# A change to a kernel

A Trainium2 kernel in raw Bass. Each change is traced through the code before it is run; then its result is given, and at the end why.

## The inputs

From the reference program:

~~~python
kernel_name = 'mk_perceiver_d2_seqx_r4_2e2080'
~~~

The reference program's inputs, by name, type and shape:

~~~text
x: float32 [1, 256, 512]
ctx_2048: float32 [1, 4096, 512]
L0_xattn_Wq: float32 [512, 512]
L0_xattn_Wk: float32 [512, 512]
L0_xattn_Wv: float32 [512, 512]
L0_attn_Wq: float32 [512, 512]
L0_attn_bq: float32 [512]
L0_attn_Bq: float32 [16, 512]
L0_attn_Aq: float32 [512, 16]
L0_attn_Wk: float32 [512, 512]
L0_attn_bk: float32 [512]
L0_attn_Bk: float32 [16, 512]
L0_attn_Ak: float32 [512, 16]
L0_attn_Wv: float32 [512, 512]
L0_attn_bv: float32 [512]
L0_attn_Bv: float32 [16, 512]
L0_attn_Av: float32 [512, 16]
L0_attn_Wo: float32 [512, 512]
L0_attn_bo: float32 [512]
L0_attn_Bo: float32 [16, 512]
L0_attn_Ao: float32 [512, 16]
L0_ffn_gate_w: float32 [16, 512]
L0_ffn_w_gate: float32 [16, 512, 352]
L0_ffn_w_up: float32 [16, 512, 352]
L0_ffn_w_down: float32 [16, 352, 512]
L0_ffn_ws_gate: float32 [512, 704]
L0_ffn_ws_up: float32 [512, 704]
L0_ffn_ws_down: float32 [704, 512]
L1_xattn_wq: float32 [512, 512]
L1_xattn_bq: float32 [512]
L1_xattn_wkv: float32 [1024, 512]
L1_xattn_bkv: float32 [1024]
L1_xattn_wp: float32 [512, 512]
L1_xattn_bp: float32 [512]
L1_attn_wq: float32 [512, 512]
L1_attn_wk: float32 [512, 128]
L1_attn_wv: float32 [512, 128]
L1_attn_wo: float32 [512, 512]
L1_ffn_wg: float32 [32, 512]
L1_ffn_w1: float32 [32, 512, 192]
L1_ffn_v1: float32 [32, 512, 192]
L1_ffn_w2: float32 [32, 192, 512]
~~~

## The kernel

This version passes the check below. Parts that the changes do not touch are left out, as marked.

~~~python
from contextlib import ExitStack
import concourse.bass as bass
import numpy as np
from concourse import mybir
F32 = mybir.dt.float32
F32R = mybir.dt.float32r
F16 = mybir.dt.float16
BF16 = mybir.dt.bfloat16
I32 = mybir.dt.int32
ALU = mybir.AluOpType
ACT = mybir.ActivationFunctionType
AX = mybir.AxisListType.X
P = 128
D = 512
NC = D // P
L = 256
NT = L // P
M = 4096
MT = M // P
# ... lines 20 to 23 left out
def stage_setup(nc, ctx, A):
# ... lines 25 to 27 left out
    g.xnT = ctx.enter_context(nc.sbuf_tensor("x_norm_T", [P, NC, L], F32))
    g.ident = ctx.enter_context(nc.sbuf_tensor("ident", [P, P], F32))
    g.ident16 = ctx.enter_context(nc.sbuf_tensor("ident16", [P, P], F16))
    g.ones = ctx.enter_context(nc.sbuf_tensor("ones", [P, P], F32))
    g.zeros = ctx.enter_context(nc.sbuf_tensor("zeros", [P, 512], BF16))
    g.neg_half = ctx.enter_context(nc.sbuf_tensor("neg_half", [P, 64], F32))
    g.psum = ctx.enter_context(nc.psum_tensor("psum", [P, 8, 512], F32))
    g.bank = [g.psum[:, i, :] for i in range(8)]
    g.norms = 0
    g.step, g.var_ready, g.rstd_ready, g.normed, g.turned = (
        ctx.enter_context(nc.semaphore("norm_" + n)) for n in ("step", "var_ready", "rstd_ready", "normed", "turned"))
    loaded = ctx.enter_context(nc.semaphore("x_loaded"))
    cleared = ctx.enter_context(nc.semaphore("ident_cleared"))
    made = ctx.enter_context(nc.semaphore("ident_made"))
    with nc.semaphore("first_of_stages") as first:
        g.stage_semaphores = range(first.num, 256)
    with nc.Block() as block:
        @block.sync
        def _(sp):
            sp.dma_start(g.x[:, :, :], A["x"]).then_inc(loaded, 16)
            sp.wait_ge(loaded, 16)
        @block.gpsimd
        def _(pool):
# ... lines 51 to 55 left out
            pool.affine_select(out=g.ident[:, :], in_=g.ident[:, :], compare_op=ALU.not_equal, fill=1.0,
                               base=0, pattern=[[-1, P]], channel_multiplier=1).then_inc(made, 1)
# ... lines 58 to 70 left out
            def _(sp):
                if i:
                    sp.sem_clear(g.stage_semaphores)
                prefetch(sp)
# ... lines 75 to 90 left out
            def _(pool):
                pool.wait_ge(g.var_ready, i + 1)
                pool.tensor_tensor(rstd[:, :], veps[:, :], g.neg_half[:, 0:NT], ALU.pow).then_inc(g.rstd_ready, 1)
            @block.tensor
            def _(pe):
                pe.wait_ge(g.normed, NT * (i + 1))
                for c in range(NC):
                    for t in range(NT):
                        last = pe.transpose(g.bank[c // 2][:, (c % 2) * L + t * P:(c % 2) * L + (t + 1) * P],
                                            g.xn[:, t, c * P:(c + 1) * P], g.ident[:, :])
                    if c % 2:
                        last.then_inc(g.turned, 1)
            @block.scalar
            def _(act):
                act.wait_ge(g.turned, 2 * i + 2)
                act.activation(g.xnT[:, 2:4, :].rearrange("p c n -> p (c n)"), g.bank[1][:, :], ACT.Copy)
# ... lines 107 to 110 left out
        def _(sp):
            sp.dma_start(out, g.x[:, :, :]).then_inc(stored, 16)
            sp.wait_ge(stored, 16)
XH = 32
XHD = D // XH
# ... lines 116 to 118 left out
class WeightSplit:
    def __init__(self, nc, ctx, tag, src, raw, hi, lo):
        self.src, self.raw, self.hi, self.lo = src, raw, hi, lo
        self.loaded = [ctx.enter_context(nc.semaphore(f"{tag}loaded{c}")) for c in range(NC)]
# ... lines 123 to 149 left out
def stage_cross0(nc, g, A):
    with ExitStack() as ctx:
        def sb(name, shape, dt):
            return ctx.enter_context(nc.sbuf_tensor("x0_" + name, shape, dt))
        def sem(name):
            return ctx.enter_context(nc.semaphore("x0_" + name))
        HH, HP, HG = XH // 2, XH // 4, XH // 8
        HW = HH * XHD
        STEPS = 2 * MT
        SLOTS = 4
# ... lines 160 to 166 left out
        wq = sb("wq", [P, NC, D], F32)
        wq_loaded = sem("wq_loaded")
# ... lines 169 to 200 left out
        probs = sb("probs", [P, HG, 4 * L], F32)
# ... lines 202 to 204 left out
        (q_projected, q_squared, q_step, q_stacked, q_turned, q_placed, w_rounded, w_split) = (
            sem(n) for n in ("q_projected", "q_squared", "q_step", "q_stacked", "q_turned", "q_placed",
                             "w_rounded", "w_split"))
# ... lines 208 to 215 left out
        acc, s_bank, kv_bank, turn_bank = g.bank[0:2], g.bank[2:6], g.bank[6], g.bank[7]
# ... lines 217 to 228 left out
        with nc.Block() as block:
            @block.sync
            def _(sp):
                with sp.Fori(0, MT // SLOTS - 1) as i:
                    for u in range(SLOTS):
                        sp.wait_ge(ctx_split, 4 * i + u + 1)
                        load_context(sp, u, 4 * i + u + SLOTS)
                with sp.Fori(0, MT // SLOTS) as i:
                    for u in range(SLOTS):
                        sp.wait_ge(ctx_split, 4 * i + u + MT - SLOTS + 1)
                        load_context(sp, u, 4 * i + u)
            @block.gpsimd
            def _(pool):
                pool.memset(vals[:, :, :, XHD:XHD + 1], 1.0).then_inc(consts_ready, 1)
            @block.tensor
            def _(pe):
                def project(s, c, out, at):
                    a = [b[:, s, c * P:(c + 1) * P] for b in (ctx_hi, ctx_lo)]
                    w = [b[:, c, at:at + HW] for b in (w_hi, w_lo)]
                    return product3(pe, out, a, w, c == 0, c == NC - 1)
# ... lines 249 to 266 left out
                def score(n, s, half, grp):
                    pe.wait_ge(probs_ready, 4 * n + grp + 1)
                    for b in range(2):
                        for a in range(2):
                            rows = slice(64 * a, 64 * a + 64)
# ... lines 272 to 275 left out
                def weigh(n, s, grp):
                    pe.wait_ge(probs_ready, 4 * n + grp + 1 + 2)
                    for q in range(4):
                        at = (q % 2) * 2 * L + (q // 2) * L
                        last = pe.matmul(acc[grp // 2][32 * q:32 * q + XHD + 1, (grp % 2) * L:(grp % 2 + 1) * L],
                                         vals[:, s % 2, 4 * grp + q, :], probs[:, grp, at:at + L],
                                         start=False, stop=False, skip_group_check=True)
                    last.then_inc(pv_done, 1)
# ... lines 284 to 397 left out
            def _(dve):
# ... lines 399 to 418 left out
                def stack(n, s):
                    scale = rs[:, (s % 2) * HH:(s % 2 + 1) * HH].unsqueeze(2).to_broadcast([P, HH, XHD])
# ... lines 421 to 449 left out
                for t in range(NT):
                    scale = q_rs[:, t * XH:(t + 1) * XH].unsqueeze(2).to_broadcast([P, XH, XHD])
# ... lines 452 to 490 left out
            def _(act):
                for b in range(2):
                    act.activation(oT[:, 4 + 2 * b:6 + 2 * b, :].rearrange("p a n -> p (a n)"), acc[b],
                                   ACT.Copy).then_inc(oT_ready, 1)
            @block.tensor
            def _(pe):
                for i in range(2):
                    for t in range(NT):
                        for grp in range(4 * i, 4 * i + 4):
                            if i and t == 0 and grp % 2 == 0:
                                pe.wait_ge(oT_ready, grp // 2 - 1)
                            last = pe.transpose(g.bank[4 + 2 * t + i][:, (grp % 4) * P:(grp % 4 + 1) * P],
                                                oT[:, grp, t * P:(t + 1) * P], g.ident[:, :])
                        last.then_inc(oT_turned, 1)
# ... lines 505 to 520 left out
def attention_core(nc, g, tag, pairs, scale, q_of, k_of, pv_of, mask, outT):
    LAG, TAKE_LAG, S_BANKS, SLOTS = 4, 2, 4, 5
    items = pairs * NT
    with ExitStack() as ctx:
        def sb(name, shape, dt):
            return ctx.enter_context(nc.sbuf_tensor(tag + name, shape, dt))
        def sem(name):
            return ctx.enter_context(nc.semaphore(tag + name))
        masked = sb("masked", [P, SLOTS, 2, L], F32) if mask is not None else None
        probs = sb("probs", [P, SLOTS, 2, L], F32)
        probsT = sb("probsT", [P, 2, NT, 2, L], F32)
        peak = sb("peak", [P, items, 2], F32)
        shift = sb("shift", [P, items, 2], F32)
        total = sb("total", [P, items, 2], F32)
        inverse = sb("inverse", [P, items, 2], F32)
        (scores_ready, masked_ready, peak_ready, shift_ready, exps_ready, inverse_ready, probs_a_ready, probs_b_ready, turned,
         probsT_ready, pv_done) = (sem(n) for n in ("scores_ready", "masked_ready", "peak_ready", "shift_ready",
                                                    "exps_ready", "inverse_ready", "probs_a_ready", "probs_b_ready", "turned",
                                                    "probsT_ready", "pv_done"))
        with nc.Block() as block:
            @block.tensor
            def _(pe):
# ... lines 543 to 553 left out
                def values(p):
                    pe.wait_ge(probsT_ready, NT * p + NT)
                    for v, a, kt, o, start in pv_of(p):
                        last = pe.matmul(o, v, probsT[:, p % 2, kt, a, :], start=start, stop=True,
                                         skip_group_check=True)
# ... lines 559 to 614 left out
            def _(pool):
                for i in range(items):
                    pool.wait_ge(inverse_ready, i + 1)
                    pool.tensor_scalar(probs[:, i % SLOTS, 0, :], probs[:, i % SLOTS, 0, :],
                                       inverse[:, i, 0:1], None, ALU.mult).then_inc(probs_a_ready, 1)
            @block.scalar
            def _(act):
                def exps(i):
# ... lines 623 to 625 left out
                    for a in range(2):
                        s = (masked[:, i % SLOTS, a, :] if mask is not None
                             else g.bank[i % S_BANKS][:, a * L:(a + 1) * L])
                        act.activation(probs[:, i % SLOTS, a, :], s, ACT.Exp, bias=shift[:, i, a:a + 1],
                                       scale=scale, accum_out=total[:, i, a:a + 1]).then_inc(exps_ready, 1)
                def take(i):
                    p, t = i // 2, i % 2
                    act.wait_ge(turned, i + 1)
                    if p >= 2:
                        act.wait_ge(pv_done, p - 1)
                    act.activation(probsT[:, p % 2, :, :, t * P:(t + 1) * P],
                                   g.bank[4 + t][:, :].rearrange("p (k a n) -> p k a n", k=NT, a=2),
                                   ACT.Copy).then_inc(probsT_ready, 1)
# ... lines 639 to 643 left out
                act.wait_ge(pv_done, pairs)
                act.activation(outT[:, 2:4, :].rearrange("p c n -> p (c n)"), g.bank[7][:, :], ACT.Copy)
A_H, A_HD, RANK, LORA = 16, 32, 16, 0.5
def stage_attn0(nc, g, A):
    with ExitStack() as ctx:
        def sb(name, shape, dt):
            return ctx.enter_context(nc.sbuf_tensor("a0_" + name, shape, dt))
        def sem(name):
            return ctx.enter_context(nc.semaphore("a0_" + name))
# ... lines 653 to 657 left out
        qT = sb("qT", [P, NC, L], F32)
        k_pad = sb("k_pad", [P, A_H, L], F32)
        v = sb("v", [P, NT, D], F32)
        outT = sb("outT", [P, NC, L], F32)
        w_loaded = [sem("w_loaded_" + n) for n in names]
        down_loaded, up_loaded, low_made, low_cleared, pad_cleared, q_done, k_done, v_done, lowo_made = (
            sem(n) for n in ("down_loaded", "up_loaded", "low_made", "low_cleared", "pad_cleared", "q_done",
                             "k_done", "v_done", "lowo_made"))
        def prefetch(sp):
            sp.dma_start(down[:, :, :, :], A["a0_down"]).then_inc(down_loaded, 16)
            sp.dma_start(up[:, :, :], A["a0_up"]).then_inc(up_loaded, 16)
            for n in (1, 0, 2, 3):
                sp.dma_start(w[n][:, :, :], A["a0_w" + names[n] + "T"]).then_inc(w_loaded[n], 16)
        stage_layernorm(nc, g, "ln_a0_", prefetch)
        with nc.Block() as block:
            @block.gpsimd
            def _(pool):
                pool.memset(low[:, :, :], 1.0).then_inc(low_cleared, 1)
                pool.memset(k_pad[:, :, :], 0.0).then_inc(pad_cleared, 1)
            @block.tensor
            def _(pe):
# ... lines 679 to 686 left out
                for n in (1, 0):
# ... lines 688 to 693 left out
                    last.then_inc((q_done, k_done)[n], 1)
# ... lines 695 to 701 left out
                last.then_inc(v_done, 1)
            @block.vector
            def _(dve):
                dve.wait_ge(low_cleared, 1)
                dve.wait_ge(low_made, 1)
                for n in range(3):
                    dve.tensor_scalar(low[0:RANK, n, :], g.bank[n][0:RANK, 0:L], LORA, None,
                                      ALU.mult).then_inc(lowo_made, 1)
                dve.wait_ge(pad_cleared, 1)
                dve.wait_ge(k_done, 1)
# ... lines 712 to 717 left out
            def _(act):
                act.wait_ge(q_done, 1)
                for b in range(2):
                    act.activation(qT[:, 2 * b:2 * b + 2, :].rearrange("p c n -> p (c n)"), g.bank[4 + b][:, :],
                                   ACT.Copy)
                act.wait_ge(v_done, 1)
                for t in range(NT):
                    act.activation(v[:, t, :], g.bank[t][:, :], ACT.Copy)
        def pv_of(p):
            for kt in range(NT):
                for a in range(2):
                    h = 2 * p + a
                    m, j = h // 4, h % 4
                    yield (v[:, kt, h * A_HD:(h + 1) * A_HD], a, kt,
                           g.bank[6 + m // 2][32 * j:32 * j + 32, (m % 2) * L:(m % 2 + 1) * L], kt == 0)
        attention_core(nc, g, "a0c_", A_H // 2, A_HD ** -0.5,
                       lambda p, t: qT[:, p // 2, t * P:(t + 1) * P],
                       lambda p: k_pad[:, 2 * p:2 * p + 2, :].rearrange("p a n -> p (a n)"), pv_of, None, outT)
        low2, low2_made, out_done = sem("low2"), sem("low2_made"), sem("out_done")
        with nc.Block() as block:
            @block.tensor
            def _(pe):
                for c in range(NC):
                    last = pe.matmul(g.bank[0][0:RANK, 0:L], down[:, c, 3, :], outT[:, c, :],
                                     start=(c == 0), stop=(c == NC - 1))
                last.then_inc(low2, 1)
                pe.wait_ge(w_loaded[3], 16)
                for t in range(NT):
                    for c in range(NC):
                        pe.matmul(g.bank[2 + t][:, :], outT[:, c, t * P:(t + 1) * P], w[3][:, c, :],
                                  start=(c == 0), stop=False)
                    pe.wait_ge(low2_made, 1)
                    pe.matmul(g.bank[2 + t][:, :], low[:, 3, t * P:(t + 1) * P], up[:, 3, :],
                              start=False, stop=True).then_inc(out_done, 1)
            @block.vector
            def _(dve):
                dve.wait_ge(low2, 1)
                dve.tensor_scalar(low[0:RANK, 3, :], g.bank[0][0:RANK, 0:L], LORA, None,
                                  ALU.mult).then_inc(low2_made, 1)
                for t in range(NT):
                    dve.wait_ge(out_done, t + 1)
                    dve.tensor_tensor(g.x[:, t, :], g.x[:, t, :], g.bank[2 + t][:, :], ALU.add)
B_H, B_HD, B_KV = 32, 16, 8
def stage_attn1(nc, g, A):
    with ExitStack() as ctx:
        def sb(name, shape, dt):
# ... lines 764 to 863 stand in the diff
def round_to_grid(dve, tiles, grid, per_grid, done, count):
    T = range(len(tiles))
    def col(a, i):
        return a[:, i:i + 1]
    for step, run in enumerate((
            lambda i: dve.tensor_reduce(col(grid, i), tiles[i], AX, ALU.max, apply_absolute_value=True),
            lambda i: dve.tensor_scalar(col(grid, i), col(grid, i), 1.0 / QMAX, 1e-8, ALU.mult, ALU.max),
            lambda i: dve.reciprocal(col(per_grid, i), col(grid, i)),
            lambda i: dve.tensor_scalar(tiles[i], tiles[i], col(per_grid, i), ROUND, ALU.mult, ALU.add),
            lambda i: dve.tensor_scalar(tiles[i], tiles[i], ROUND + QMAX, ROUND - QMAX, ALU.min, ALU.max),
            lambda i: dve.tensor_scalar(tiles[i], tiles[i], ROUND, col(grid, i), ALU.subtract, ALU.mult))):
        for i in T:
            if step:
                dve.wait_ge(done, count + len(tiles) * (step - 1) + i + 1)
            run(i).then_inc(done, 1)
    count += 6 * len(tiles)
    dve.wait_ge(done, count)
    return count
def stage_cross1(nc, g, A):
    with ExitStack() as ctx:
        def sb(name, shape, dt, c=ctx):
            return c.enter_context(nc.sbuf_tensor("x1_" + name, shape, dt))
        def sem(name):
            return ctx.enter_context(nc.semaphore("x1_" + name))
        keys_dram = nc.dram_tensor("x1_keys_dram", (MT // 2, 2, P, NC, 2 * P), F32, kind="Internal").ap()
        wpT = sb("wpT", [P, NC, D], F32)
        q_stack = sb("q_stack", [P, Y_H, L], F32R)
        bias = sb("bias", [P, 2, NC], F32)
        vals = sb("vals", [P, MT, D], F32)
        peaks = sb("peaks", [P, NT, Y_H, MT // 4], F32)
        pass_scope = ExitStack()
        qT_hi = sb("qT_hi", [P, NC, L], F32R, pass_scope)
        qT_lo = sb("qT_lo", [P, NC, L], F32R, pass_scope)
        stack_stored = sem("stack_stored")
        ctx_raw = sb("ctx_raw", [P, 2, NC, 2 * P], F32, pass_scope)
        ctx_loaded = [sem("ctx_loaded0"), sem("ctx_loaded1")]
        w_hi = sb("w_hi", [P, NC, 2 * D], F32R, pass_scope)
        w_lo = sb("w_lo", [P, NC, 2 * D], F32R, pass_scope)
        with ExitStack() as c1:
            wq = sb("wq", [P, NC, D], F32, c1)
# ... lines 904 to 906 left out
            qT = sb("qT", [P, NC, L], F32, c1)
            per_grid = sb("per_grid", [P, 16], F32, c1)
            grid = sb("grid", [P, 16], F32, c1)
            (wq_loaded, wp_loaded, bias_loaded, grid_step, x_rounded, wq_rounded,
             wp_rounded, x_turned, w_turned, w_copied, x_copied, q_done, q_ready, split) = (sem(n) for n in (
# ... lines 912 to 916 left out
            def prefetch(sp):
                sp.dma_start(wq[:, :, :], A["x1_wq"]).then_inc(wq_loaded, 16)
                sp.dma_start(wp[:, :, :], A["x1_wp"]).then_inc(wp_loaded, 16)
                sp.dma_start(bias[:, :, :], A["x1_bias"]).then_inc(bias_loaded, 16)
                kv.load(sp)
                for s in range(2):
                    sp.dma_start(ctx_raw[:, s, :, :], A["ctxT2"][s]).then_inc(ctx_loaded[s], 16)
            stage_layernorm(nc, g, "ln_x1_", prefetch)
            with nc.Block() as block:
                @block.gpsimd
                def _(pool):
                    for c in range(NC):
                        kv.rest(pool, c)
                @block.vector
                def _(dve):
# ... lines 932 to 934 left out
                    dve.wait_ge(wq_loaded, 16)
# ... lines 936 to 943 left out
                    dve.wait_ge(q_done, 1)
                    for m in range(NC):
                        dve.tensor_scalar(qT[:, m, :], g.bank[2 + m // 2][:, (m % 2) * L:(m % 2 + 1) * L],
                                          bias[:, 0, m:m + 1], Y_HD ** -0.5, ALU.add, ALU.mult).then_inc(q_ready, 1)
                    dve.wait_ge(q_ready, NC)
                    dve.tensor_copy(qT_hi[:, :, :], qT[:, :, :]).then_inc(split, 1)
# ... lines 950 to 953 left out
                def _(pe):
# ... lines 955 to 976 left out
                    last.then_inc(q_done, 1)
                    turn(wp, wp_rounded)
                @block.scalar
                def _(act):
                    for b in range(2):
                        act.wait_ge(x_turned, b + 1)
                        act.activation(xqT[:, 2 * b:2 * b + 2, :].rearrange("p c n -> p (c n)"), g.bank[b][:, :],
                                       ACT.Copy).then_inc(x_copied, 1)
                    for c in range(NC):
                        kv.round(act, c)
                    for i, dst in enumerate((wqT, wpT)):
                        for c in range(NC):
                            act.wait_ge(w_turned, NC * i + c + 1)
                            act.activation(dst[:, c, :], g.bank[4 + c][:, :], ACT.Copy).then_inc(w_copied, 1)
        with ExitStack() as c2:
# ... lines 992 to 995 left out
            hi_stored = [sem("hi_stored0"), sem("hi_stored1")]
            lo_stored = [sem("lo_stored0"), sem("lo_stored1")]
            keys_lo_ready = sem("keys_lo_ready")
            ctx_hi_ready, ctx_split, unit_done, unit_taken, keys_hi_ready, scores_ready, scores_read = (
# ... lines 1000 to 1012 left out
            with nc.Block() as block:
# ... lines 1014 to 1057 left out
                def _(pe):
# ... lines 1059 to 1077 left out
                    def score(k, u, i, banks, read):
                        m, t = i // NT, i % NT
                        pe.wait_ge(scores_read, NC * NT * k + read + 1)
                        for j in range(BANKS):
                            rows = slice(32 * j, 32 * j + 32)
                            last = pe.matmul(banks[j], qT_hi[rows, m, t * P:(t + 1) * P], keys_hi[rows, u, m, :],
                                             start=True, stop=True)
                        last.then_inc(scores_ready, 1)
# ... lines 1086 to 1168 left out
        def load_keys(sp, n, s, cs=slice(0, NC), loaded=None):
# ... lines 1170 to 1174 left out
        with nc.sbuf_tensor("x1_peak", [P, NT, Y_H], F32) as peak, nc.sbuf_tensor("x1_peakT", [Y_H, L], F32R) as peakT:
            peak_found, peak_turned, peak_taken, peak_placed = (
                sem(n) for n in ("peak_found", "peak_turned", "peak_taken", "peak_placed"))
            with nc.Block() as block:
                @block.vector
                def _(dve):
                    dve.tensor_reduce(peak[:, :, :], peaks[:, :, :, :], AX, ALU.max).then_inc(peak_found, 1)
                    dve.wait_ge(peak_turned, 1)
                    dve.tensor_scalar(peakT[:, :], g.bank[0][0:Y_H, 0:L], -1.0, None, ALU.mult).then_inc(peak_taken, 1)
                @block.tensor
                def _(pe):
                    for b in g.bank[4:8]:
                        pe.matmul(b[:, :], g.zeros[:, 0:P], g.zeros[:, :], start=True, stop=False,
                                  skip_group_check=True)
                    pe.wait_ge(peak_found, 1)
                    for t in range(NT):
                        last = pe.transpose(g.bank[0][0:Y_H, t * P:(t + 1) * P], peak[:, t, :], g.ident[:, :])
                    last.then_inc(peak_turned, 1)
                @block.gpsimd
                def _(pool):
                    pool.memset(k_stack[3 * Y_HD:3 * Y_HD + 1, 0, :, :].bitcast(F32), 1.0)
                @block.scalar
                def _(act):
                    act.activation(k_stack[3 * Y_HD:3 * Y_HD + 1, 1, :, :].rearrange("p h (a n) -> p (h a) n", n=P),
                                   g.ones[3 * Y_HD:3 * Y_HD + 1, :].unsqueeze(1).to_broadcast([1, 2 * Y_H, P]),
                                   ACT.Copy)
                @block.sync
                def _(sp):
                    load_keys(sp, 0, 0, slice(0, NC // 2), k_first)
                    sp.wait_ge(peak_taken, 1)
                    sp.dma_start(q_stack[3 * Y_HD:3 * Y_HD + 1, :, :].bitcast(F32), peakT[:, :].bitcast(F32)).then_inc(peak_placed, 16)
                    load_keys(sp, 0, 0, slice(NC // 2, NC))
                    load_keys(sp, 1, 1)
                    sp.wait_ge(peak_placed, 16)
        with ExitStack() as c4:
            RING, LAG, BANKS = Y_PAIRS, 4, 4
            probs = sb("probs", [P, RING, 2 * L], F32, c4)
            warm = sb("warm", [P, 1], F32, c4)
            s_ready, probs_ready, pv_done, added = (
# ... lines 1214 to 1222 left out
            with nc.Block() as block:
                @block.sync
                def _(sp):
                    with sp.Fori(0, MT // 4 - 1) as i:
                        for s in range(2):
                            sp.wait_ge(s_ready, 16 * (2 * i + s) + 16)
                            load_keys(sp, 2 * i + s + 2, s)
# ... lines 1230 to 1265 left out
                def _(pe):
                    def add_up(p, src):
                        for a in range(2):
                            h = 2 * p + a
                            grp, q = h // 4, (h % 4 + 2) % 4
                            last = pe.matmul(g.bank[6 + grp // 2][32 * q:32 * q + 32, (grp % 2) * L:(grp % 2 + 1) * L],
                                             g.ones[:, 0:32], src[:, p, a * L:(a + 1) * L], start=False, stop=False,
                                             skip_group_check=True)
# ... lines 1274 to 1332 left out
                def _(sp):
                    sp.dma_start(bv[:, :], A["x1_bv"]).then_inc(bv_loaded, 16)
                    sp.dma_start(bp[:, :], A["x1_bp"]).then_inc(bp_loaded, 16)
# ... lines 1336 to 1392 left out
def stage_moe(nc, g, A, tag, experts, best, hidden, shared, normalise):
    total = experts + shared
    widths = [min(P, hidden - f) for f in range(0, hidden, P)]
    FC = len(widths)
    FULL = sum(w == P for w in widths)
    PACKED = widths[-1] <= P // 2
    rows = [slice(0, w) for w in widths]
# ... lines 1400 to 1402 left out
    with ExitStack() as ctx:
        def sb(name, shape, dt, c=ctx):
            return c.enter_context(nc.sbuf_tensor(tag + name, shape, dt))
        def sem(name):
            return ctx.enter_context(nc.semaphore(tag + name))
# ... lines 1408 to 1457 left out
        with nc.Block() as block:
            @block.sync
            def _(sp):
                with sp.Fori(0, total // 2 - 1) as i:
                    for u in range(2):
                        sp.wait_ge(gu_split, NC * (2 * i + u) + NC)
                        load_up(sp, 2 * i + u + 2, u)
                        sp.wait_ge(w_split, 2 * i + u + 1)
                        load_down(sp, 2 * i + u + 2, u)
# ... lines 1467 to 1529 left out
            def _(dve):
# ... lines 1531 to 1574 left out
                def add(e, u, t):
# ... lines 1576 to 1648 left out
def stage_moe1(nc, g, A):
    tag, E, BEST, H = "m1_", 32, 8, 192
    PAIRS, FC, REST = E // 2, 3, H - P
    with ExitStack() as ctx:
        def sb(name, shape, dt):
            return ctx.enter_context(nc.sbuf_tensor(tag + name, shape, dt))
        def sem(name):
            return ctx.enter_context(nc.semaphore(tag + name))
# ... lines 1657 to 1715 left out
        with nc.Block() as block:
# ... lines 1717 to 1747 left out
            def _(act):
# ... lines 1749 to 1754 left out
                def activate(k, j):
                    for f in range(2):
                        count = 4 * k + 2 * j + f + 1
                        src = gu_bank[2 * j][:, 0:L] if f == 0 else gu_bank[2 * j + 1][gate_rows[j], 0:L]
# ... lines 1759 to 1793 left out
            def _(dve):
# ... lines 1795 to 1798 left out
                def find_maximum():
# ... lines 1800 to 1803 left out
                    dve.tensor_scalar(stat[:, :, 0:1], top[:, :, 0:1], -1.0, None, ALU.mult).then_inc(shift_ready, 1)
                    return n
                def route_tokens(n):
                    dve.wait_ge(exps_ready, NT)
                    n = after(dve.reciprocal(stat[:, :, 2:3], stat[:, :, 1:2]), n)
                    for t in range(NT):
# ... lines 1810 to 1818 left out
                        dve.tensor_scalar(r, r, stat[:, t, 3:4], None, ALU.mult).then_inc(route_ready, 1)
# ... lines 1820 to 1827 left out
                def hide(k, j):
                    for f in range(2):
# ... lines 1830 to 1832 left out
                        dve.tensor_tensor(h[r, c, :], silu[r, c, :], ups, ALU.mult).then_inc(h_ready, 1)
                def weigh(k, u):
                    dve.wait_ge(h_ready, 4 * k + 8)
                    dve.wait_ge(weight_loaded[u], 64 * (k // 2 + 1) if isinstance(k, int) else 32 * k + 64 - 32 * u)
                    dve.tensor_tensor(hw[:, :, :], h[:, :, :],
                                      weight[:, u, :, :], ALU.mult).then_inc(scaled, 1)
# ... lines 1839 to 1869 left out
                for t in range(NT):
                    dve.wait_ge(y_done, PAIRS + 2)
# ... lines 1872 to 1907 left out
                last.then_inc(route_turned, 1)
                def body(k, u, at):
                    if at + 1 < PAIRS:
                        for j in range(2):
                            up(k + 1, 1 - u, j)
                    down(k, u)
                turns(pe, body)
STAGES = {"x0": stage_cross0, "a0": stage_attn0, "m0": stage_moe0,
          "x1": stage_cross1, "a1": stage_attn1, "m1": stage_moe1}
def perceiver(nc, A, out, stages=tuple(STAGES)):
    with ExitStack() as ctx:
        g = stage_setup(nc, ctx, A)
        for name in stages:
            STAGES[name](nc, g, A)
        stage_finish(nc, ctx, g, out)
def chunked(w):
    return np.ascontiguousarray(w.reshape(-1, P, w.shape[-1]).transpose(1, 0, 2))
def lay_out(inputs):
    a = {k: np.asarray(v) for k, v in inputs.items()}
    ctx_rows = a["ctx_2048"][0]
    out = {
        "x": np.ascontiguousarray(a["x"][0].reshape(NT, P, D).transpose(1, 0, 2)),
        "ctxT": np.ascontiguousarray(ctx_rows.reshape(MT, P, NC, P).transpose(0, 3, 2, 1).reshape(MT, P, D)),
        "x0_wqT": chunked(a["L0_xattn_Wq"].T),
    }
    kv = np.concatenate([a["L0_xattn_Wk"], a["L0_xattn_Wv"]], axis=0)
    wk, wv = kv[0::2], kv[1::2]
    out["x0_wkvT"] = chunked(np.concatenate([w[D // 2 * half:D // 2 * (half + 1)] for half in range(2)
                                             for w in (wk, wv)], axis=0).T)
    out["a0_down"] = np.ascontiguousarray(np.stack([chunked(a[f"L0_attn_B{n}"].T) for n in "qkvo"], axis=2))
    out["a0_up"] = np.ascontiguousarray(np.stack(
# ... lines 1939 to 1950 stand in the diff
    out["x1_wkvT"] = chunked(a["L1_xattn_wkv"].T)
    out["x1_bias"] = np.ascontiguousarray(
        np.stack([a["L1_xattn_bq"], a["L1_xattn_bkv"][:D]]).reshape(2, NC, P).transpose(2, 0, 1))
    out["x1_bv"] = np.ascontiguousarray(np.broadcast_to(a["L1_xattn_bkv"][None, D:], (P, D)))
    out["x1_bp"] = np.ascontiguousarray(a["L1_xattn_bp"][None])
    def experts(tag, gate, wg, wu, wd):
        out[tag + "gate"] = chunked(gate.T)
        gu = np.concatenate([wg, wu], axis=2)
        rest = wg.shape[2] % P
        if rest <= P // 2:
            gu = np.concatenate([w[:, :, f:f + P] for f in range(0, wg.shape[2], P) for w in (wg, wu)], axis=2)
        out[tag + "gu"] = np.ascontiguousarray(gu.reshape(gu.shape[0], NC, P, -1).transpose(0, 2, 1, 3))
        out[tag + "down"] = np.ascontiguousarray(wd)
    def halves(w, axis):
        return np.stack(np.split(w, 2, axis=axis))
    experts("m0_", a["L0_ffn_gate_w"],
            np.concatenate([a["L0_ffn_w_gate"], halves(a["L0_ffn_ws_gate"], 1)]),
            np.concatenate([a["L0_ffn_w_up"], halves(a["L0_ffn_ws_up"], 1)]),
            np.concatenate([a["L0_ffn_w_down"], halves(a["L0_ffn_ws_down"], 0)]))
    out["m1_gate"] = chunked(a["L1_ffn_wg"].T)
    wg, wu, wd = a["L1_ffn_w1"], a["L1_ffn_v1"], a["L1_ffn_w2"]
    rest = np.stack([wu[:, :, P:], wg[:, :, P:]], axis=2)
    rest[1::2] = rest[1::2, :, ::-1]
    gu = np.concatenate([wg[:, :, :P], wu[:, :, :P], rest.reshape(rest.shape[0], D, -1)], axis=2)
    out["m1_gu"] = np.ascontiguousarray(gu.reshape(gu.shape[0], NC, P, -1).transpose(0, 2, 1, 3))
    out["m1_down"] = np.ascontiguousarray(np.stack(
        [wd[0::2, :P], wd[1::2, :P], np.concatenate([wd[0::2, P:], wd[1::2, P:]], axis=1)], axis=2))
    return out
def kernel(**inputs):
    import concourse.bacc as bacc
    from concourse.bass_utils import run_bass_kernel_spmd
    arrays = {f"in_{name}": array for name, array in lay_out(inputs).items()}
    nc = bacc.Bacc("TRN2", target_bir_lowering=False, num_devices=1)
    A = {name[3:]: nc.dram_tensor(name, array.shape, mybir.dt.from_np(array.dtype), kind="ExternalInput").ap()
# ... lines 1985 to 1989 left out
~~~

## The check

Each version is built for the chip and then run in the instruction-level simulator with its race detector on. The run must end, and the outputs must be finite and agree with the reference within bounds. A version can fail by a data race, a semaphore race, a deadlock, NaN or inf, wrong values, a read of memory that it has not written, or a refusal by the build. The simulator fills memory that was never written with NaN and refuses most reads of bytes that still belong to an earlier tile.

## Change 1, to the kernel above

~~~diff
--- before.py
+++ after.py
@@ -764,100 +764,215 @@
             return ctx.enter_context(nc.sbuf_tensor("a1_" + name, shape, dt))
         def sem(name):
             return ctx.enter_context(nc.semaphore("a1_" + name))
+        J, PAIRS, SEEN = B_H // B_KV, B_KV // 2, L + P
+        keys_dram = nc.dram_tensor("a1_keys_dram", (B_KV * B_HD, L), F32, kind="Internal").ap()
         wq = sb("wq", [P, NC, D], F32)
-        wk = sb("wk", [P, NC, D], F32)
+        wk = sb("wk", [P, NC, B_KV * B_HD], F32)
         wv = sb("wv", [P, NC, B_KV * B_HD], F32)
         wo = sb("wo", [P, NC, D], F32)
-        rows = sb("rows", [P, 8], F32)
-        mask = sb("mask", [P, NT, L], F32)
-        qT = sb("qT", [P, NC, L], F32)
-        k_pad = sb("k_pad", [P, B_H, L], F32)
-        v = sb("v", [P, NT, B_KV, 3, B_HD], F32)
-        outT = sb("outT", [P, NC, L], F32)
-        wq_loaded, wk_loaded, wv_loaded, wo_loaded, rows_loaded, v_cleared, mask_cleared, q_done, k_done, v_done = (
-            sem(n) for n in ("wq_loaded", "wk_loaded", "wv_loaded", "wo_loaded", "rows_loaded", "v_cleared",
-                             "mask_cleared", "q_done", "k_done", "v_done"))
+        kT = sb("kT", [P, L], F32)
+        q_pad = sb("q_pad", [P, B_KV, L], F32)
+        k_pad = sb("k_pad", [P, B_KV, L], F32)
+        v_pad = sb("v_pad", [P, NT, B_KV, 2 * B_HD], F32)
+        ones_pad = sb("ones_pad", [P, 2, 2 * B_HD], F32)
+        mask = sb("mask", [P, 2, P], F32)
+        mask16 = sb("mask16", [P, 2, 2, P], BF16)
+        ident16 = sb("ident_bf16", [P, P], BF16)
+        peak = sb("peak", [P, NT, B_H], F32)
+        peakT = sb("peakT", [B_H, L], F32)
+        probs = sb("probs", [P, 2, J, SEEN], F32)
+        inverse = sb("inverse", [P, 2, L], F32)
+        outT = sb("outT", [P, PAIRS, L], F32)
+        (wq_loaded, wk_loaded, wv_loaded, wo_loaded, k_cleared, mask_cleared, mask_cut, mask_made, v_cleared,
+         k_done, k_taken, k_stored, k_placed, q_done, q_taken, q_placed, v_done, v_taken, tops_ready, tops_read, peak_turned,
+         peak_taken, peak_placed, scores_ready, probs_ready, pv_done, inverted, divided, out_done) = (
+             sem(n) for n in (
+                 "wq_loaded", "wk_loaded", "wv_loaded", "wo_loaded", "k_cleared", "mask_cleared", "mask_cut",
+                 "mask_made", "v_cleared", "k_done", "k_taken", "k_stored", "k_placed", "q_done", "q_taken", "q_placed",
+                 "v_done", "v_taken", "tops_ready", "tops_read", "peak_turned", "peak_taken", "peak_placed",
+                 "scores_ready", "probs_ready", "pv_done", "inverted", "divided", "out_done"))
+        ORDER = list(range(0, B_KV, 2)) + list(range(1, B_KV, 2))
+        acc = g.bank[4:8]
         def prefetch(sp):
-            for dst, name, s in ((wk, "a1_wk", wk_loaded), (wq, "a1_wq", wq_loaded), (wv, "a1_wv", wv_loaded),
-                                 (wo, "a1_wo", wo_loaded)):
-                sp.dma_start(dst[:, :, :], A[name]).then_inc(s, 16)
-            sp.dma_start(rows[:, :], A["rows16"]).then_inc(rows_loaded, 16)
+            sp.dma_start(wk[:, :, :], A["a1_wk"]).then_inc(wk_loaded, 16)
+            sp.dma_start(wq[:, :, :], A["a1_wq"]).then_inc(wq_loaded, 16)
+            sp.dma_start(wv[:, :, :], A["a1_wv"]).then_inc(wv_loaded, 16)
         stage_layernorm(nc, g, "ln_a1_", prefetch)
         with nc.Block() as block:
+            @block.sync
+            def _(sp):
+                sp.wait_ge(k_cleared, 1)
+                sp.wait_ge(k_taken, 1)
+                sp.dma_start(keys_dram, kT[:, :]).then_inc(k_stored, 16)
+                sp.wait_ge(k_stored, 16)
+                for j in range(J):
+                    sp.dma_start(k_pad[32 * j:32 * j + B_HD, :, :],
+                                 keys_dram.rearrange("(n d) k -> d n k", d=B_HD)).then_inc(k_placed, 16)
+                sp.wait_ge(q_taken, 2)
+                for j in range(J):
+                    sp.dma_start(q_pad[32 * j:32 * j + B_HD, 1::2, :],
+                                 q_pad[32 * j + B_HD:32 * j + 2 * B_HD, 0::2, :]).then_inc(q_placed, 16)
+                sp.dma_start(wo[:, :, :], A["a1_wo"]).then_inc(wo_loaded, 16)
+                sp.wait_ge(q_placed, 16 * J)
+                sp.wait_ge(peak_taken, 1)
+                for j in range(J):
+                    sp.dma_start(q_pad[32 * j + B_HD:32 * j + B_HD + 1, :, :],
+                                 peakT[B_KV * j:B_KV * j + B_KV, :]).then_inc(peak_placed, 16)
             @block.gpsimd
             def _(pool):
-                pool.memset(v[:, :, :, :, :].rearrange("p t h s d -> p (t h s d)"), 0.0).then_inc(v_cleared, 1)
-                pool.memset(mask[:, :, :].rearrange("p t n -> p (t n)"), 0.0).then_inc(mask_cleared, 1)
+                pool.memset(k_pad[:, :, :], 1.0).then_inc(k_cleared, 1)
+                pool.memset(mask[:, :, :], 0.0).then_inc(mask_cleared, 1)
+                pool.tensor_copy(ident16[:, :], g.ident[:, :])
                 pool.wait_ge(mask_cleared, 1)
-                for t in range(NT):
-                    pool.affine_select(out=mask[:, t, :], in_=mask[:, t, :], compare_op=ALU.is_ge, fill=-1e10,
-                                       base=-P * t, pattern=[[1, L]], channel_multiplier=-1)
+                pool.affine_select(out=mask[:, 0, :], in_=mask[:, 0, :], compare_op=ALU.is_ge, fill=-1e10,
+                                   base=0, pattern=[[1, P]], channel_multiplier=-1).then_inc(mask_cut, 1)
+                pool.affine_select(out=mask[:, 1, :], in_=mask[:, 1, :], compare_op=ALU.is_ge, fill=-1e10,
+                                   base=0, pattern=[[-1, P]], channel_multiplier=1).then_inc(mask_cut, 1)
+                pool.wait_ge(mask_cut, 2)
+                pool.tensor_copy(mask16[:, :, 0, :], mask[:, :, :])
+                pool.tensor_copy(mask16[:, :, 1, :], mask[:, :, :]).then_inc(mask_made, 1)
+                pool.memset(v_pad[:, :, :, :], 0.0)
+                pool.memset(ones_pad[:, :, :], 0.0).then_inc(v_cleared, 1)
+                pool.wait_ge(v_cleared, 1)
+                for a in range(2):
+                    last = pool.memset(ones_pad[:, a, a * B_HD:(a + 1) * B_HD], 1.0)
+                last.then_inc(v_cleared, 1)
             @block.tensor
             def _(pe):
-                for n, w, loaded, done in ((1, wk, wk_loaded, k_done), (0, wq, wq_loaded, q_done)):
-                    pe.wait_ge(loaded, 16)
-                    for m in range(NC):
-                        o = g.bank[4 + 2 * n + m // 2][:, (m % 2) * L:(m % 2 + 1) * L]
-                        for c in range(NC):
-                            last = pe.matmul(o, w[:, c, m * P:(m + 1) * P], g.xnT[:, c, :], start=(c == 0),
-                                             stop=(c == NC - 1))
-                    last.then_inc(done, 1)
+                def tops(i):
+                    n = ORDER[i]
+                    if i >= 2:
+                        pe.wait_ge(tops_read, i - 1)
+                    banks = g.bank[4 * (i % 2):4 * (i % 2) + 4]
+                    for t in range(NT):
+                        for j in range(J):
+                            pe.matmul(banks[j][:, t * L:t * L + L - t * P],
+                                      q_pad[32 * j:32 * j + B_HD, n, t * P:(t + 1) * P],
+                                      k_pad[32 * j:32 * j + B_HD, n, t * P:L], start=(t == 0), stop=False,
+                                      skip_group_check=True)
+                    for j in range(J):
+                        last = pe.matmul(banks[j].rearrange("p (t k) -> p t k", t=NT)[:, :, 0:P], ident16[:, :],
+                                         mask16[:, 0, :, :], start=False, stop=True, skip_group_check=True)
+                    last.then_inc(tops_ready, 1)
+                def score(n):
+                    if n:
+                        pe.wait_ge(probs_ready, n)
+                    for kt, at in ((1, 0), (0, L)):
+                        for j in range(J):
+                            rows = slice(32 * j, 32 * j + B_HD + 1)
+                            wide = P * (kt + 1)
+                            pe.matmul(g.bank[j][:, at:at + wide], k_pad[rows, n, kt * P:(kt + 1) * P],
+                                      q_pad[rows, n, 0:wide], start=(kt == 1), stop=False, skip_group_check=True)
+                    for j in range(J):
+                        last = pe.matmul(g.bank[j][:, P:SEEN], ident16[:, :],
+                                         mask16[:, 1, :, :].rearrange("p a k -> p (a k)"), start=False, stop=True,
+                                         skip_group_check=True)
+                    last.then_inc(scores_ready, 1)
+                def weigh(n):
+                    pe.wait_ge(probs_ready, n + 1)
+                    p, a = n // 2, n % 2
+                    for at_out, w in ((0, None), (L, ones_pad[:, a, :])):
+                        for kt, at in ((1, 0), (0, L)):
+                            wide = P * (kt + 1)
+                            for j in range(J):
+                                last = pe.matmul(acc[p][32 * j:32 * j + 32, at_out:at_out + wide],
+                                                 v_pad[:, kt, n, :] if w is None else w,
+                                                 probs[:, n % 2, j, at:at + wide], start=False, stop=False,
+                                                 skip_group_check=True)
+                    last.then_inc(pv_done, 1)
+                def project(c):
+                    pe.wait_ge(divided, c + 1)
+                    for t in range(NT):
+                        last = pe.matmul(g.bank[t][:, :], outT[:, c, t * P:(t + 1) * P], wo[:, c, :],
+                                         start=(c == 0), stop=(c == NC - 1))
+                        if c == NC - 1:
+                            last.then_inc(out_done, 1)
+                pe.wait_ge(wk_loaded, 16)
+                for c in range(NC):
+                    last = pe.matmul(g.bank[0][:, 0:L], wk[:, c, :], g.xnT[:, c, :], start=(c == 0),
+                                     stop=(c == NC - 1))
+                last.then_inc(k_done, 1)
+                pe.wait_ge(wq_loaded, 16)
+                for m in range(NC):
+                    for c in range(NC):
+                        last = pe.matmul(g.bank[6 + m // 2][:, (m % 2) * L:(m % 2 + 1) * L],
+                                         wq[:, c, m * P:(m + 1) * P], g.xnT[:, c, :], start=(c == 0),
+                                         stop=(c == NC - 1))
+                    if m % 2:
+                        last.then_inc(q_done, 1)
+                pe.wait_ge(mask_made, 1)
+                pe.wait_ge(k_placed, 16 * J)
+                pe.wait_ge(q_taken, 2)
+                for i in range(B_KV):
+                    if i == B_KV // 2:
+                        pe.wait_ge(q_placed, 16 * J)
+                    tops(i)
                 pe.wait_ge(wv_loaded, 16)
+                pe.wait_ge(tops_read, B_KV - 1)
                 for t in range(NT):
                     for c in range(NC):
                         last = pe.matmul(g.bank[t][:, 0:P], g.xnT[:, c, t * P:(t + 1) * P], wv[:, c, :],
                                          start=(c == 0), stop=(c == NC - 1))
                 last.then_inc(v_done, 1)
+                pe.wait_ge(tops_read, B_KV)
+                for t in range(NT):
+                    last = pe.transpose(g.bank[2][0:B_H, t * P:(t + 1) * P], peak[:, t, :], g.ident[:, :])
+                last.then_inc(peak_turned, 1)
+                for b in acc:
+                    pe.matmul(b, g.zeros[:, 0:P], g.zeros[:, :], start=True, stop=False, skip_group_check=True)
+                pe.wait_ge(v_cleared, 2)
+                pe.wait_ge(v_taken, 1)
+                pe.wait_ge(peak_placed, 16 * J)
+                score(0)
+                for n in range(B_KV):
+                    if n + 1 < B_KV:
+                        score(n + 1)
+                    weigh(n)
+                pe.wait_ge(wo_loaded, 16)
+                for c in range(PAIRS):
+                    project(c)
             @block.vector
             def _(dve):
-                dve.wait_ge(rows_loaded, 16)
                 dve.wait_ge(k_done, 1)
-                for h in range(0, B_H // 2):
-                    m, j = h // 8, h % 8
-                    dve.tensor_scalar(k_pad[:, h, :], g.bank[6 + m // 2][:, (m % 2) * L:(m % 2 + 1) * L],
-                                      rows[:, j:j + 1], None, ALU.mult)
+                dve.tensor_copy(kT[:, :], g.bank[0][:, 0:L]).then_inc(k_taken, 1)
+                for i in range(B_KV):
+                    n, at = ORDER[i], 4 * (i % 2)
+                    dve.wait_ge(tops_ready, i + 1)
+                    for t in range(NT):
+                        last = dve.tensor_reduce(
+                            peak[:, t, :].rearrange("p (j n) -> p j n", n=B_KV)[:, :, n:n + 1]
+                            .rearrange("p j n -> p (j n)"),
+                            g.psum[:, at:at + 4, t * L:t * L + L - t * P], AX, ALU.max)
+                    last.then_inc(tops_read, 1)
+                dve.wait_ge(peak_turned, 1)
+                dve.tensor_scalar(peakT[:, :], g.bank[2][0:B_H, 0:L], -1.0, None, ALU.mult).then_inc(peak_taken, 1)
+                for p in range(PAIRS):
+                    dve.wait_ge(pv_done, 2 * p + 2)
+                    dve.reciprocal(inverse[:, p % 2, :], acc[p][:, L:2 * L]).then_inc(inverted, 1)
+                    dve.wait_ge(inverted, p + 1)
+                    dve.tensor_tensor(outT[:, p, :], acc[p][:, 0:L], inverse[:, p % 2, :],
+                                      ALU.mult).then_inc(divided, 1)
+                for t in range(NT):
+                    dve.wait_ge(out_done, t + 1)
+                    dve.tensor_tensor(g.x[:, t, :], g.x[:, t, :], g.bank[t][:, :], ALU.add)
             @block.scalar
             def _(act):
-                act.wait_ge(rows_loaded, 16)
-                act.wait_ge(k_done, 1)
-                for h in range(B_H // 2, B_H):
-                    m, j = h // 8, h % 8
-                    act.activation(k_pad[:, h, :], g.bank[6 + m // 2][:, (m % 2) * L:(m % 2 + 1) * L],
-                                   ACT.Copy, scale=rows[:, j:j + 1])
-                act.wait_ge(q_done, 1)
                 for b in range(2):
-                    act.activation(qT[:, 2 * b:2 * b + 2, :].rearrange("p c n -> p (c n)"), g.bank[4 + b][:, :],
-                                   ACT.Copy, scale=B_HD ** -0.5)
-                act.wait_ge(v_cleared, 1)
+                    act.wait_ge(q_done, b + 1)
+                    act.activation(q_pad[:, 4 * b:4 * b + 4:2, :], g.bank[6 + b].rearrange("p (m q) -> p m q", m=2),
+                                   ACT.Copy, scale=B_HD ** -0.5).then_inc(q_taken, 1)
+                act.wait_ge(v_cleared, 2)
                 act.wait_ge(v_done, 1)
                 for t in range(NT):
-                    act.activation(v[:, t, :, 1, :], g.bank[t][:, 0:P].rearrange("p (h d) -> p h d", d=B_HD),
-                                   ACT.Copy)
-        def pv_of(p):
-            m, j = p // 4, p % 4
-            o = g.bank[6 + m // 2][32 * j:32 * j + 32, (m % 2) * L:(m % 2 + 1) * L]
-            for a in range(2):
-                for kt in range(NT):
-                    w = v[:, kt, p // 2, :, :].rearrange("p s d -> p (s d)")[:, (1 - a) * B_HD:(3 - a) * B_HD]
-                    yield w, a, kt, o, a == 0 and kt == 0
-        attention_core(nc, g, "a1c_", B_H // 2, 1.0,
-                       lambda p, t: qT[:, p // 4, t * P:(t + 1) * P],
-                       lambda p: k_pad[:, 2 * p:2 * p + 2, :].rearrange("p a n -> p (a n)"), pv_of, mask, outT)
-        out_done = sem("out_done")
-        with nc.Block() as block:
-            @block.tensor
-            def _(pe):
-                pe.wait_ge(wo_loaded, 16)
-                for t in range(NT):
-                    for c in range(NC):
-                        last = pe.matmul(g.bank[2 + t][:, :], outT[:, c, t * P:(t + 1) * P], wo[:, c, :],
-                                         start=(c == 0), stop=(c == NC - 1))
-                    last.then_inc(out_done, 1)
-            @block.vector
-            def _(dve):
-                for t in range(NT):
-                    dve.wait_ge(out_done, t + 1)
-                    dve.tensor_tensor(g.x[:, t, :], g.x[:, t, :], g.bank[2 + t][:, :], ALU.add)
+                    src = g.bank[t][:, 0:P].rearrange("p (n d) -> p n d", d=B_HD)
+                    for a in range(2):
+                        last = act.activation(v_pad[:, t, a::2, a * B_HD:(a + 1) * B_HD], src[:, a::2, :], ACT.Copy)
+                last.then_inc(v_taken, 1)
+                for n in range(B_KV):
+                    act.wait_ge(scores_ready, n + 1)
+                    if n >= 2:
+                        act.wait_ge(pv_done, n - 1)
+                    act.activation(probs[:, n % 2, :, :], g.psum[:, 0:4, 0:SEEN], ACT.Exp).then_inc(probs_ready, 1)
 Y_H, Y_HD = 16, 32
 Y_PAIRS = Y_H // 2
 QMAX = 127.0
@@ -1939,12 +2054,12 @@
         [np.concatenate([a[f"L0_attn_A{n}"].T, a[f"L0_attn_b{n}"][None]], axis=0) for n in "qkvo"], axis=1))
     for n in "qkvo":
         out[f"a0_w{n}T"] = chunked(a[f"L0_attn_W{n}"].T)
-    out["a1_wq"] = chunked(a["L1_attn_wq"])
-    wk = a["L1_attn_wk"].reshape(D, B_KV, 1, B_HD)
-    out["a1_wk"] = chunked(np.broadcast_to(wk, (D, B_KV, B_H // B_KV, B_HD)).reshape(D, D))
+    heads = [B_H // B_KV * (2 * m + a) + j for m in range(B_KV // 2) for j in range(B_H // B_KV) for a in range(2)]
+    order = np.concatenate([np.arange(B_HD * h, B_HD * (h + 1)) for h in heads])
+    out["a1_wq"] = chunked(a["L1_attn_wq"][:, order])
+    out["a1_wk"] = chunked(a["L1_attn_wk"])
     out["a1_wv"] = chunked(a["L1_attn_wv"])
-    out["a1_wo"] = chunked(a["L1_attn_wo"])
-    out["rows16"] = np.ascontiguousarray(np.repeat(np.eye(8, dtype=np.float32), B_HD, axis=0))
+    out["a1_wo"] = chunked(a["L1_attn_wo"][order])
     out["ctxT2"] = np.ascontiguousarray(ctx_rows.reshape(MT // 2, 2 * P, NC, P).transpose(0, 3, 2, 1))
     out["x1_wq"] = chunked(a["L1_xattn_wq"])
     out["x1_wp"] = chunked(a["L1_xattn_wp"])
~~~

### Trace

1. Hunks in order.
 - Buffers: `k_pad` shrinks to [P,8,L]. `kT`, `q_pad`, `v_pad`, `ones_pad`, `mask16`, `ident16`, `peak`, `peakT`, `probs`, `inverse` and the DRAM tensor `a1_keys_dram` are new; `rows`, `qT` and `v` go.
 - Prefetch now loads `wk`, `wq`, `wv`; `wo` moves into the block.
 - SP: key, query and peak placement DMAs. Pool: constants and masks.
 - PE: `tops`, `score`, `weigh`, `project` on banks 0-7. DVE: maxima, division, residual. ACT: q, v, exp.
 - `attention_core` and the second block go.
 - `lay_out`: heads of `wq` columns and `wo` rows are permuted, `wk` is not repeated, `rows16` goes.

2. Head order. `heads` runs m, j, a with head 4(2m+a)+j, so chunk m, partition 32j+16a+d holds kv group n=2m+a, member j. ACT copies bank 6 (m=0,1) into `q_pad[:, 0:4:2]`, n=0,2, and bank 7 into n=4,6. Rows 32j..+15 of even n are right; rows 32j+16..+31 belong to n+1. The DMA `q_pad[32 * j:32 * j + B_HD, 1::2, :]` from `0::2` at +16 moves them to n=1,3,5,7. The mapping is right.

3. Keys. `kT` partition is 16n+d; it goes to DRAM, and after `k_stored` 16 the view "(n d) k -> d n k" fills rows 32j..+15 with [16,8,256]. SP waited for `k_cleared`, so the memset does not overwrite the keys; the DMAs do not touch row 32j+16, which keeps 1.0. The DRAM read follows the write's full semaphore, which is the ordering the Trainium skill's DMA page demands. PE waits `k_placed` 64, all four DMAs, so partial counts cannot satisfy it.

4. Are the masks ready and of the right sense? Old code kept k - q >= 0. Slot 0 keeps i - p >= 0 (p is the query, i the key); slot 1 keeps p - i >= 0 (p is the key, i the query). Both mean k >= q. Pool waits `mask_cleared` before the selects and `mask_cut` 2 before the copies. `ident16` precedes `mask_made` on Pool; each core takes its share in order and completion needs all eight, so the last increment covers the earlier copies. -1e10 is finite in bf16.

5. `tops`. i=0: n=0, banks 0-3. t=0 writes columns 0:256 with `start=True`; t=1 writes 256:384 with `start=False`. By the skill's PSUM page the first clears the written bits of the bank, so t=1 overwrites cleanly. The mask adds on `[:, :, 0:P]`, columns 0:128 and 256:384, exactly the two diagonal blocks. Each row tile j has its own bank, and the mask matmul uses all rows, so two disjoint row tiles never share a bank. K is 16 at start partitions 0/32/64/96, legal.

6. Bank reuse in `tops`. i=1 uses banks 4-7, and banks 6-7 held q: `pe.wait_ge(q_taken, 2)` covers the ACT reads. Bank 0 held k: DVE's `k_taken` goes through SP and `k_placed` to PE. i=2 waits `tops_read` 1, i=7 waits 6, which is the reading of i=5, the same banks. i=4 is n=1 and waits `q_placed` 64. Even-n rows read earlier are disjoint from the odd-n bytes being written.

7. DVE maxima read `g.psum[:, at:at+4, ...]`, [P,4,256] then [P,4,128], all written columns. The output is `peak[:, t, 8j+n]`, four elements of step 8. Does `.rearrange("p j n -> p (j n)")` accept a step-8 dim joined with a size-1 dim? The result is one expressible stride; whether the builder drops the unit dim is not shown. This remains a small uncertainty. The eight values of n fill all 32 columns before `tops_read` 8.

8. Middle section on PE. V writes banks 0 and 1 after `tops_read` 7, the reading of i=6 on banks 0-3. The transposes of `peak` go to bank 2 after `tops_read` 8, [128,32] to [32,128] twice. The zero matmuls on banks 4-7 come after the same wait, so the i=7 reads are over; they write 0 and set all bits, as the later `start=False` chains need. ACT reads banks 0-1, DVE bank 2, PE writes 4-7: no shared bank.

9. Peak rows. `peakT` row is 8j+n; the DMA source `8j:8j+8` goes to row 32j+16 for n=0..7, both 2048 elements in the same order. Does it overwrite odd-head queries still wanted? Row 32j+16 of even n was the source of `q_placed`; SP waits `q_placed` 64 first. `tops` read only rows up to 32j+15. PE waits `peak_placed` 64 before `score(0)`. Closed.

10. `score`. K=17: q·k - peak. kt=1 gives columns 0:256 (keys 128-255, all queries), kt=0 gives 256:384 (keys 0-127, queries 0-127). The mask on 128:384 covers kt=1 queries 128-255 and kt=0 queries 0-127, the diagonals. All 384 columns are written before the exp. `score(0)` overwrites banks 0-1 after `v_taken` and bank 2 after `peak_placed`, which follows the DVE read. `score(1)` waits `probs_ready` 1; `score(7)` waits 7.

11. ACT exp reads banks 0-3, [P,4,384], into a probs slot n%2. n=2 waits `pv_done` 1; n=7 waits 6, which is `weigh(5)`, the same slot. PE order is score(0), score(1), weigh(0), score(2), weigh(1): score(2) needs `probs_ready` 2, exp(1) needs scores_ready 2. exp(2) needs `pv_done` 1, issued before. No cycle.

12. `v_pad` is zeroed by Pool, then filled by ACT after `v_cleared` 2; for odd n the values sit in columns 16:32, matching `ones_pad[:, a, :]`. PE waits both `v_cleared` 2 and `v_taken`. The ACT copies complete in queue order, so the last increment suffices. `weigh` adds columns 0:256 and 0:128, then 256:512 and 256:384. Column tiles j take disjoint quadrants of one bank. The denominator includes k=q, so no zero row after n=2p+1.

13. Division. DVE waits `pv_done` 2p+2; in `weigh`, PE's next writes go to acc[p+1]. The reciprocal is awaited with `inverted` p+1 before the multiply, which has one PSUM input. The inverse slot at p=2 is rewritten after `inverted` 2, behind p=0's multiply on the FIFO engine. `project` writes banks 0 and 1 after `weigh(7)` had `probs_ready` 8, so the exp reads are over; `wo` rows carry the same order as `outT`. The residual waits `out_done` 1 and 2 on different banks.

14. Deadlock pass: PE needs SP's key DMAs, which need DVE's `k_taken`, which needs only `k_done`. SP's `q_taken` wait needs `q_done`, issued before PE's long wait. `peak_taken` needs `peak_turned`, reached after `tops_read` 8. Every chain starts from a load or a Pool memset. `rows_loaded` and `rows16` vanish together in the printed code.

15. Buffers shrink (k_pad by 24 KiB, probs smaller), so space closes. The riskiest access is the peak row written into `q_pad` row 32j+16, closed by `sp.wait_ge(q_placed, 16 * J)` and `pe.wait_ge(peak_placed, 16 * J)`. Only the unit-dim rearrange of step 7 stays open at the build. The forecast is a pass.

Verdict before the run: it passes the check (chance of passing: 85 in 100).

### Result

The version passed the check. It also gave the right result on a Trainium2 chip.

## Why change 1 passed

A near version failed with a data race:

~~~text
PsumBankConflict: PSUM bank conflict (core 0): PE WRITE(psum) and the earlier DVE READ(psum) both use PSUM bank 6, partitions 0-31, and nothing orders them: the earlier instruction is DVE instruction #1609 and engine PE is only synchronized with DVE instructions through #1608.
Prior Instruction I-9332 : DVE Reciprocal wait:S[a1_pv_done]>=2 out=[dt.float32@a1_inverse_set:[[512, 128], [1, 256]]] in=[dt.float32@psum_set+3072:[[4096, 128], [1, 256]]]  update:S[a1_inverted]++1
[cut]
~~~

From that version to this one:

~~~diff
--- before.py
+++ after.py
@@ -793,5 +793,5 @@
                  "scores_ready", "probs_ready", "pv_done", "inverted", "divided", "out_done"))
         ORDER = list(range(0, B_KV, 2)) + list(range(1, B_KV, 2))
-        acc, total = g.bank[4:6], g.bank[6:8]
+        acc = g.bank[4:8]
         def prefetch(sp):
             sp.dma_start(wk[:, :, :], A["a1_wk"]).then_inc(wk_loaded, 16)
@@ -872,9 +872,9 @@
                     pe.wait_ge(probs_ready, n + 1)
                     p, a = n // 2, n % 2
-                    for b, w in ((acc[p // 2], None), (total[p // 2], ones_pad[:, a, :])):
+                    for at_out, w in ((0, None), (L, ones_pad[:, a, :])):
                         for kt, at in ((1, 0), (0, L)):
                             wide = P * (kt + 1)
                             for j in range(J):
-                                last = pe.matmul(b[32 * j:32 * j + 32, (p % 2) * L:(p % 2) * L + wide],
+                                last = pe.matmul(acc[p][32 * j:32 * j + 32, at_out:at_out + wide],
                                                  v_pad[:, kt, n, :] if w is None else w,
                                                  probs[:, n % 2, j, at:at + wide], start=False, stop=False,
@@ -919,5 +919,5 @@
                     last = pe.transpose(g.bank[2][0:B_H, t * P:(t + 1) * P], peak[:, t, :], g.ident[:, :])
                 last.then_inc(peak_turned, 1)
-                for b in acc + total:
+                for b in acc:
                     pe.matmul(b, g.zeros[:, 0:P], g.zeros[:, :], start=True, stop=False, skip_group_check=True)
                 pe.wait_ge(v_cleared, 2)
@@ -948,9 +948,8 @@
                 dve.tensor_scalar(peakT[:, :], g.bank[2][0:B_H, 0:L], -1.0, None, ALU.mult).then_inc(peak_taken, 1)
                 for p in range(PAIRS):
-                    at = slice((p % 2) * L, (p % 2 + 1) * L)
                     dve.wait_ge(pv_done, 2 * p + 2)
-                    dve.reciprocal(inverse[:, p % 2, :], total[p // 2][:, at]).then_inc(inverted, 1)
+                    dve.reciprocal(inverse[:, p % 2, :], acc[p][:, L:2 * L]).then_inc(inverted, 1)
                     dve.wait_ge(inverted, p + 1)
-                    dve.tensor_tensor(outT[:, p, :], acc[p // 2][:, at], inverse[:, p % 2, :],
+                    dve.tensor_tensor(outT[:, p, :], acc[p][:, 0:L], inverse[:, p % 2, :],
                                       ALU.mult).then_inc(divided, 1)
                 for t in range(NT):
~~~

The easiest place to break was PSUM bank sharing between `weigh` on PE and the division on DVE. `score`, `tops` and the v projection reuse banks behind explicit waits, but `weigh(n)` waits only for `probs_ready`, never for DVE.

What keeps it right is `acc = g.bank[4:8]` with `acc[p]`: each pair p owns one bank, values in columns 0:256 and sums in 256:512. DVE reads `acc[p]` only after `pv_done` 2p+2, the last PE write to that bank. Later `weigh` calls go to `acc[p+1]`, and `project` uses banks 0 and 1.

The near version put two pairs in each bank: `total[p // 2]` is bank 6 for p=0 and p=1. The message names DVE `Reciprocal`, waiting `a1_pv_done` >= 2 and reading psum at +3072, which is bank 6 column 0: p=0. The unordered PE write to bank 6, partitions 0-31, is likely the ones matmul of `weigh(2)`, since PE has no wait on `inverted` there. Columns differ, but the bank is shared.

The rule is in the message and on the skill's PSUM page: two engines on one bank and quadrant collide whatever the columns. That page reports such collisions on trn2; the near version's run on a chip is not shown.

The trace in hindsight. Steps 12 and 13 decided it: each pair writes its own bank, and "PE's next writes go to acc[p+1]" is the point the near version lacks.

One false step. Step 15: "k_pad by 24 KiB": the old `k_pad` held 32 x 256 fp32, 32 KiB per partition, the new 8 x 256, 8 KiB, so 24 KiB is right; but "probs smaller" is false: `attention_core`'s [P,5,2,256] fp32 took 10 KiB, and the new `probs` takes 2 x 4 x 384 x 4 bytes = 12 KiB. The space still closes, as the build shows.

The pass settles the open doubt of step 7: the builder takes the unit-dim rearrange. Step 15 named the peak row as riskiest; the bank split was the nearer risk.

To carry over. When PE accumulates for a later item while DVE reads a finished one, check that the two items lie in different PSUM banks or quadrants, or that PE waits for the read; disjoint columns of one bank and quadrant do not suffice.
